# Causal attention and a top-8-of-64 expert layer with residual sum

A Trainium2 kernel in raw Bass, and a series of changes to it. Each change is traced through the code, then its result is given.

The kernel normalises 1024 tokens and runs causal attention in eight blocks of head group and query half, together with a feed-forward layer that sends every token to 8 of 64 experts. `attention_order` and `expert_order` build one unit list; PE makes scores, `pv` products and expert matmuls in PSUM banks, ACT does exponentials and evacuations, DVE does maxima, routing and sums, and Pool makes constants, zeroes future keys and issues the indirect DMAs. The SP queue loads expert rows and weights in quads of four tiles through a ring of four buffers, and places the negated maxima into `qT`. Counting semaphores order the engines: a producer raises one per unit, and a consumer waits for a count that covers its unit before it reads or overwrites.

## The inputs

The reference program's inputs, by name, type and shape:

~~~text
L0_attn_x: float32 [1, 1024, 256]
L0_attn_wq: float32 [256, 256]
L0_attn_wk: float32 [256, 256]
L0_attn_wv: float32 [256, 256]
L0_attn_wo: float32 [256, 256]
L0_ffn_gate_weight: float32 [64, 256]
L0_ffn_w_gate: float32 [64, 256, 96]
L0_ffn_w_up: float32 [64, 256, 96]
L0_ffn_w_down: float32 [64, 96, 256]
~~~

## The kernel

This version passes the check below. Parts that the changes do not touch are left out, as marked.

~~~python
import math
from contextlib import ExitStack
import concourse.bass as bass
from concourse import mybir
F32 = mybir.dt.float32
F32R = mybir.dt.float32r
BF16 = mybir.dt.bfloat16
I32 = mybir.dt.int32
U32 = mybir.dt.uint32
ALU = mybir.AluOpType
ACT = mybir.ActivationFunctionType
AX = mybir.AxisListType
P = 128
N = 1024
D = 256
NT = N // P
DC = D // P
H = 16
DK = D // H
HG = 4
G = H // HG
VW = 32
E = 64
K = 8
I = 96
ROW = 320
EXP, DEST, WGT = D, D + K, D + 2 * K
LROW = D + 3 * K
W_ROW = DC * 2 * I + D
MASKED = -1.0e30
TAKEN = -3.0e38
EPS = 1e-5
LN_BATCHES = (0, 2, 5, NT)
PAIRS = N * K
EG = 4
QUADS = E // EG
XT = P // EG
SPARE_TILES = (2,) + 7 * (1,) + 8 * (0,)
SPARES = [(q, s) for q in range(QUADS) for s in range(SPARE_TILES[q])]
CAP = P + XT * max(SPARE_TILES)
RING = 4
NB = 2 * EG
LEFT_QUADS = 16
LEFTS = EG * LEFT_QUADS
Q_ROW = EG * W_ROW + (EG + 1) * LROW
BOUNDED = "the tables are made with first slots clamped to PAIRS and experts to E - 1"
B_BANKS, PV_BANKS, A_BANKS = (0, 1, 2), (3, 4), (5, 6, 7)
T_BANKS, GU_BANKS, DOWN_BANKS, LATE_A_BANKS = (0, 1), (2, 3), (4, 5), (6, 7)
HALF = N // 2
CT = NT // 2
BLOCKS = ((0, 0), (1, 0), (2, 0), (0, 1), (1, 1), (2, 1), (3, 0), (3, 1))
AHEAD = 26
NEG_LAG = 2
LAG = 2
DOWN_LAG = 2
P_SLOTS = 4
RANK_STEP, WEIGHT_STEP, SCATTER_STEP, SORT_STEP = 0, 1, 2, 4
SCATTER_UNITS = 100
TILE_STEPS = (8, 10, 12, 13, 14, 16)
EARLY_BLOCKS = 6
SUM_STEPS = (40, 42, 43, 45, 46, 47, 48, 49)
NEGMAX_QUADS = (10,)
SUM_LAG = 2
LATE_POST_STEP, POST_STEP, OUT_STEP = 38, 43, 45
SLOT_ROWS = VW
def spares_until(q):
    return sum(SPARE_TILES[:max(q, 0)])
def cap(q):
    return P + XT * SPARE_TILES[q]
def a_units(i):
    width = (i + 1) * P
    return [(0, width)] if width <= 512 else [(0, 512), (512, width - 512)]
def key_tiles(c):
    return list(range((c + 1) * CT))
B_STEPS = [(g, c, kt) for g, c in BLOCKS for kt in key_tiles(c)]
def first_step(m):
    return B_STEPS.index(BLOCKS[m] + (0,))
def last_step(m):
    return first_step(m) + len(key_tiles(BLOCKS[m][1])) - 1
def queries(s):
    g, c, kt = B_STEPS[s]
    return max(kt * P - c * HALF, 0), HALF
def on_diagonal(s):
    g, c, kt = B_STEPS[s]
    return kt >= c * CT
def attention_order():
    stream = []
    for m, (g, c) in enumerate(BLOCKS):
        units = [("max", g, i, j, u) for i in range(c * CT, (c + 1) * CT) for u in range(len(a_units(i)))
                 for j in range(HG)]
        lag = 0 if m == 1 else NEG_LAG
        if m:
            units.insert(lag, ("neg",) + BLOCKS[m - 1])
        stream += units
    stream.append(("neg",) + BLOCKS[-1])
    first = stream.index(("neg",) + BLOCKS[0]) + 1
    for t in range(NT):
        stream.insert(first + t, ("choose", t))
    for t in range(NT):
        stream.insert(3 * t + 2, ("v", t))
    order, taken = [], 0
    def ahead(count):
        nonlocal taken
        while stream and (taken < count or stream[0][0] != "max"):
            order.append(stream.pop(0))
            taken += order[-1][0] == "max"
    def others(s):
        here = []
# ... lines 109 to 129 left out
        return here
    def steps(first, end):
        for s in range(first, end + LAG):
            extra = others(s)
            if s < end:
                for j in range(HG):
                    n = s * HG + j
                    ahead(AHEAD + n + min(max(n - 32, 0) // 1, 16))
                    order.append(("b", s, j))
                    if j == HG - 1 and s >= first + LAG:
                        order.append(("pv", s - LAG))
                    if j % 2 == 1 or s == end - 1:
                        order.extend(extra[:1])
                        extra = extra[1:]
                order.extend(extra)
            else:
                order.append(("pv", s - LAG))
                order.extend(extra)
    middle = first_step(EARLY_BLOCKS)
# ... lines 149 to 158 left out
def expert_order(late_stream):
    order = [("begin",), ("T", "tile", 0), ("T", "tile", 1)]
    order += [("T", "spare", i) for i in range(SPARE_TILES[0])]
    for n in range(E + DOWN_LAG):
        q, j = divmod(n, EG)
        if n < E:
            order.append(("GU", n))
        if n + 2 < E:
            order.append(("T", "tile", n + 2))
        if j == 2:
            order += [("T", "spare", i) for i in range(spares_until(q + 1), spares_until(q + 2))]
        if n < E:
            order.append(("hidden", n))
            if n % 2 == 0:
                order += late_stream[:2]
                late_stream = late_stream[2:]
        if n >= DOWN_LAG:
            order.append(("D", "tile", n - DOWN_LAG))
        if j == 1 and q:
            order += [("D", "spare", i) for i in range(spares_until(q - 1), spares_until(q))]
    assert not late_stream
    order.append(("leftovers",))
    return order
def wait_turn(eng, semaphore, value):
    if not isinstance(value, int) or value > 0:
        eng.wait_ge(semaphore, value)
def build(nc, x, cos, sin, w_in, w_out, w_gu, w_down, out):
    ctx = ExitStack()
    with ctx:
        def sb(name, shape, dt=F32):
            return ctx.enter_context(nc.sbuf_tensor(name, shape, dt))
        def sem(name):
            return ctx.enter_context(nc.semaphore(name))
        def dram(name, shape, dt=F32):
            return nc.dram_tensor(name, shape, dt).ap()
        WIN = 3 * D + E
        slots = dram("slots", [PAIRS + CAP, ROW])
        y_all = dram("y_all", [PAIRS + (NB + 2) * P, D])
        x_sb = sb("x_sb", [P, NT, D])
        rows = sb("rows", [P, NT, ROW])
        w_out_sb = sb("w_out_sb", [P, DC, D])
        ident = sb("ident", [P, P])
        ones = sb("ones", [P, P])
        ones_b = sb("ones_b", [P, P], BF16)
        zero_b = sb("zero_b", [P, P], BF16)
        before_b = sb("before_b", [P, P], BF16)
        mask_qk = sb("mask_qk", [P, 512], BF16)
        zero = sb("zero", [P, ROW])
        part = sb("part", [P, 1])
        stats = sb("stats", [P, NT, 6])
        moments = sb("moments", [P, NT, 2])
        rstd = sb("rstd", [P, NT])
        var_eps = sb("var_eps", [P, NT])
        minus_half = sb("minus_half", [P, NT])
        v_aug = sb("v_aug", [P, NT, H, VW])
        qT = sb("qT", [P, G, N])
# ... lines 215 to 268 left out
        def part_of(flat, n, width, rows_=P):
            return flat[0:rows_, n * width:(n + 1) * width]
        att_flat = att[:, :, :].rearrange("p t d -> p (t d)")
        probs_flat = probs[:, :, :, :].rearrange("p a h n -> p (a h n)")
        attT = rows[:, :, :].rearrange("p t r -> p (t r)")[:, 0:DC * N].rearrange("p (c n) -> p c n", c=DC)
        def region(flat, first, *dims):
            names = " ".join("abcd"[:len(dims)])
            sizes = {n: d for n, d in zip("abcd", dims)}
            return flat[:, first:first + math.prod(dims)].rearrange(f"p ({names}) -> p {names}", **sizes)
# ... lines 278 to 292 left out
        def front_sb(name, shape, dt=F32):
            return front.enter_context(nc.sbuf_tensor(name, shape, dt))
# ... lines 295 to 306 left out
        def spare_rows(i):
            q, s = SPARES[i]
            return xg_more[:, 0, :] if s else xg[q % RING][:, EG, :]
        def row_loads(q):
            return 16 * sum(EG * (1 + SPARE_TILES[r]) for r in range(q % RING, q + 1, RING))
        def weight_loads(q):
            return 16 * EG * (q // RING + 1)
        y_in = [region(ring[t // EG], t % EG * K * D, K, D) for t in range(NT)]
        ps = ctx.enter_context(nc.psum_tensor("ps", [P, 8, 512], F32))
# ... lines 316 to 337 left out
        s_qT = sem("queries_ready")
        s_kT = sem("keys_ready")
        s_ap = sem("a_unit_made")
        s_ad = sem("a_unit_used")
        s_mx = sem("maxima_ready")
        s_neg = sem("negmax_ready")
        s_negd = [sem(f"negmax_placed{m}") for m in range(len(BLOCKS))]
        s_bp = sem("scores_made")
        s_be = sem("probs_ready")
        s_sel = sem("future_keys_zeroed")
        s_pv = sem("pv_done")
        s_acc = sem("att_out")
        s_att = sem("att_normalised")
        s_chosen = sem("chosen_ready")
        s_d = sem("top_differences")
        s_e = sem("top_exponentials")
        s_route = sem("rows_complete")
        s_top = sem("top_values")
        s_sloti = sem("slot_numbers")
# ... lines 357 to 373 left out
        s_wrx = [sem(f"spare_written{u}") for u in range(2)]
        s_yl = [sem(f"results_loaded{t}") for t in range(NT)]
        s_sum = sem("results_summed")
        s_xy = sem("residual_added")
        s_sorted = sem("ranks_spread")
        s_turn = sem("tile_may_be_written")
        s_last = sem("last_tiles_projected")
        s_added = sem("last_tiles_added")
        s_out = sem("stored")
        CONSTS = 12
        order = attention_order()
        a_order = [unit for unit in order if unit[0] in ("max", "neg", "total", "ranks", "sorted", "table", "post", "att", "out",
                                                         "att_first", "att_second")]
        a_no = {unit: n for n, unit in enumerate(a_order)}
        first_expert, last_expert = order.index(("begin",)), order.index(("leftovers",))
        early_units = sum(unit in a_no for unit in order[:first_expert])
        late_units = early_units + sum(unit in a_no for unit in order[first_expert:last_expert])
        fixed = {("post", len(BLOCKS) - 1): B_BANKS[0], ("att_second",): B_BANKS[1]}
        a_banks, a_before, a_last = [], [], {}
# ... lines 393 to 397 left out
        def a_bank(unit):
            return ps[:, a_banks[a_no[unit]], :]
# ... lines 400 to 405 left out
        TILES = len(t_order)
        assert TILES == len(d_order) == E + len(SPARES)
        def of_quad(numbers, q):
            if q < 0:
                return 0
            return 1 + max([numbers["tile", n] for n in range(EG * q, EG * (q + 1))]
                           + [numbers["spare", i] for i in range(spares_until(q), spares_until(q + 1))])
        def head(tile, g, j, first, width):
            return tile[j * SLOT_ROWS:(j + 1) * SLOT_ROWS, g, first:first + width]
        assert [a_no["att_first",] - a_no["out", t] for t in (CT - 2, CT - 1)] == [2, 1]
        def last_out(t):
            return ps[:, out_banks[t - CT], 0:D]
        block = ctx.enter_context(nc.Block())
        @block.sync
        def _(sp):
# ... lines 421 to 428 left out
            def zero_spare_slots():
                for r in range(0, CAP, XT):
                    sp.dma_start(slots[PAIRS + r:PAIRS + r + XT, :], zero[0:XT, :]).then_inc(s_zeroed, 16)
            def place_negmax(g, c):
                sp.wait_ge(s_neg, BLOCKS.index((g, c)) + 1)
                sp.dma_start(qT[DK::SLOT_ROWS, g, c * HALF:(c + 1) * HALF],
                             neg[:, g % 2, c, :]).then_inc(s_negd[BLOCKS.index((g, c))], 16)
            sp.wait_ge(s_zero, 1)
            zero_spare_slots()
            for g, c in BLOCKS[:EARLY_BLOCKS]:
                place_negmax(g, c)
            def quad_values(q):
                _, v = nc.values_load_multi_w_load_instructions(
                    main_row[0:1, 2 * q * EG:2 * (q + 1) * EG], engines=[mybir.EngineType.SP],
                    min_val=0, max_val=PAIRS, skip_runtime_bounds_check_because=BOUNDED)
                return v
            def load_rows(q, v):
                b = q % RING
                if q >= RING:
                    sp.wait_ge(s_T, of_quad(t_no, q - RING))
                    sp.wait_ge(s_meta, q - RING + 1)
                for j in range(EG):
                    sp.dma_start(xg[b][:, j, :], slots[bass.ds(v[2 * j], P), 0:LROW]).then_inc(s_xg[b], 16)
                    for i in range(spares_until(q), spares_until(q + 1)):
                        first = P + XT * SPARES[i][1]
                        sp.dma_start(spare_rows(i)[j * XT:(j + 1) * XT, :],
                                     slots[first:PAIRS + CAP, :][bass.ds(v[2 * j], XT), 0:LROW]).then_inc(s_xg[b], 16)
            def load_weights(q, v):
                b = q % RING
                if q >= RING:
                    sp.wait_ge(s_gu, EG * (q - RING + 1))
                for j in range(EG):
# ... lines 461 to 463 left out
                    if q < RING:
                        sp.dma_start(w_all[b][0:I, j, DC * 2 * I:W_ROW],
                                     w_down[bass.ds(expert, 1), :, :].rearrange("a i d -> (a i) d")).then_inc(s_wd[b], 16)
            def load_quad(q):
                v = quad_values(q)
                load_rows(q, v)
                load_weights(q, v)
# ... lines 471 to 473 left out
                if q == RING // 2:
                    sp.wait_ge(s_vlog, NT)
                    sp.wait_ge(s_qkT, NT)
                load_weights(q, quad_values(q))
            sp.wait_ge(s_zeroed, 16 * (CAP // XT))
            sp.wait_ge(s_scat, 16 * NT * K)
            for q in range(RING):
                load_rows(q, quad_values(q))
            for q in range(RING, QUADS):
                load_quad(q)
                if q == NEGMAX_QUADS[0]:
                    place_negmax(3, 0)
            place_negmax(3, 1)
            def left_loads(s):
                b = QUADS % RING
                _, v = nc.values_load_multi_w_load_instructions(
                    left_row[0:1, bass.ds(s * (2 * EG), 2 * EG)], engines=[mybir.EngineType.SP],
                    min_val=0, max_val=PAIRS, skip_runtime_bounds_check_because=BOUNDED)
                sp.wait_ge(s_meta, QUADS - RING + 1)
                if isinstance(s, int):
                    sp.wait_ge(s_dn, of_quad(d_no, QUADS - RING))
                else:
                    sp.wait_ge(s_dn, s * EG + TILES)
# ... lines 497 to 510 left out
            for u in range(NB):
                done = 16 * (E // NB)
                sp.wait_ge(s_wr[u], more * 16 + done if u < EG else done)
            for u in range(2):
                sp.wait_ge(s_wrx[u], 16 * len(SPARES[u::2]))
            for t in range(NT):
                sp.dma_start(y_in[t], y_all[0:PAIRS, :].rearrange("(t p k) d -> t p k d", p=P, k=K)[t]).then_inc(s_yl[t], 16)
            for t in range(NT):
                if t < CT:
                    sp.wait_ge(s_ad, a_no[("out", t)] + 1)
                else:
                    sp.wait_ge(s_added, t - CT + 1)
                sp.dma_start(out.rearrange("(t p) d -> t p d", p=P)[t], x_sb[:, t, :]).then_inc(s_out, 16)
            sp.wait_ge(s_out, 16 * NT)
        @block.gpsimd
        def _(pool):
            chained = [0]
            def link(ins):
                chained[0] += 1
                ins.then_inc(s_pchain, 1)
                pool.wait_ge(s_pchain, chained[0])
            link(pool.memset(ident[:, :], 0.0))
            pool.affine_select(out=ident[:, :], in_=ident[:, :], compare_op=ALU.not_equal, fill=1.0, base=0,
                               pattern=[[-1, P]], channel_multiplier=1).then_inc(s_ident, 1)
            pool.memset(zero[:, :], 0.0).then_inc(s_zero, 1)
            pool.memset(ones[:, :], 1.0).then_inc(s_zero, 1)
            link(pool.memset(minus_half[:, :], -0.5))
            pool.memset(rows[:, :, LROW:ROW], 0.0).then_inc(s_zero, 1)
            link(pool.memset(qk_rot[:, :, :, DK:SLOT_ROWS], 0.0))
            pool.memset(qk_rot[:, :, H:2 * H, DK:DK + 1], 1.0).then_inc(s_pad, 1)
            for lo, hi in zip(LN_BATCHES, LN_BATCHES[1:]):
                pool.wait_ge(s_var, hi)
                pool.tensor_tensor(rstd[:, lo:hi], var_eps[:, lo:hi], minus_half[:, lo:hi], ALU.pow).then_inc(s_rstd, 1)
            pool.wait_ge(s_rstd, len(LN_BATCHES) - 1)
            def constants(n):
                if n == 0:
                    pool.memset(ones_b[:, :], 1.0).then_inc(s_const, 1)
                    pool.memset(zero_b[:, :], 0.0).then_inc(s_const, 1)
                if n == 1:
                    link(pool.memset(before_b[:, :], 1.0))
                    pool.affine_select(out=before_b[:, :], in_=before_b[:, :], compare_op=ALU.is_gt, fill=0.0, base=0,
                                       pattern=[[1, P]], channel_multiplier=-1).then_inc(s_const, 1)
                if n == 3:
                    link(pool.memset(mask_qk[:, :], 0.0))
                    pool.affine_select(out=mask_qk[:, :], in_=mask_qk[:, :], compare_op=ALU.is_ge, fill=MASKED,
                                       base=HALF - P, pattern=[[-1, HALF]], channel_multiplier=1).then_inc(s_const, 1)
                if n == 4:
                    pool.iota(rows[:, :, DEST:DEST + K], [[K * P, NT], [1, K]], base=0, channel_multiplier=K,
                              allow_small_or_imprecise_dtypes=True).then_inc(s_const, 1)
                    pool.iota(part[:, :], [[0, 1]], base=0, channel_multiplier=1,
                              allow_small_or_imprecise_dtypes=True).then_inc(s_const, 1)
                if n == 6:
                    pool.iota(trash[:, :, 0:EG], [[EG * P, 2], [P, EG]], base=PAIRS, channel_multiplier=1,
                              allow_small_or_imprecise_dtypes=True).then_inc(s_const, 1)
                    pool.iota(trash[:, :, EG], [[P, 2]], base=PAIRS + NB * P, channel_multiplier=1,
                              allow_small_or_imprecise_dtypes=True).then_inc(s_const, 1)
                if n == 6:
                    pool.iota(numbers[:, :], [[1, E]], base=0, channel_multiplier=0,
                              allow_small_or_imprecise_dtypes=True).then_inc(s_const, 1)
                    pool.memset(caps[:, 0:EG], float(cap(0))).then_inc(s_const, 1)
                    wide = EG * sum(n > 0 for n in SPARE_TILES)
                    link(pool.memset(caps[:, EG:wide], float(P + XT)))
                    pool.memset(caps[:, wide:E], float(P)).then_inc(s_const, 1)
                if n == 5:
                    link(pool.memset(v_aug[:, :, :, DK:VW], 0.0))
                    pool.memset(v_aug[:, :, :, DK:DK + 1], 1.0).then_inc(s_const, 1)
            def by_head(flat):
                return flat.rearrange("p (h c) -> p h c", c=DK)
            for t in range(NT):
                pool.wait_ge(s_rope, 3 * (t + 1))
                if t >= 2:
                    pool.wait_ge(s_qkT, t - 1)
                pool.tensor_tensor(qk_rot[:, t % 2, :, 0:DK], by_head(rope_c[:, t % 2, :]), by_head(rope_s[:, t % 2, :]),
                                   ALU.add).then_inc(s_rot, 1)
                constants(t)
            def scatter(t, k):
                pool.indirect_dma_start(slots[:, :], bass.IndirectOffsetOnAxis(ap=slot_i[:, t, k:k + 1], axis=0),
                                        rows[:, t, :], None).then_inc(s_scat, 16)
            def select(s):
                lo, hi = queries(s)
                diagonal = probs[:, s % P_SLOTS, :, lo:lo + P]
                pool.wait_ge(s_be, HG * (s + 1))
                pool.affine_select(out=diagonal, in_=diagonal, compare_op=ALU.is_ge, fill=0.0, base=0,
                                   pattern=[[0, HG], [1, P]], channel_multiplier=-1).then_inc(s_sel, 1)
            pairs = [(t, k) for t in range(NT) for k in range(K)]
            for s in range(SCATTER_STEP):
                select(s)
            pool.wait_ge(s_route, 1)
            pool.wait_ge(s_zero, 3)
            pool.wait_ge(s_sloti, 1)
            units = [HG * SCATTER_STEP + 1 + SCATTER_UNITS * n // len(pairs) for n in range(len(pairs))]
            for s in range(SCATTER_STEP, first_step(EARLY_BLOCKS)):
                for n in range(HG * s + 1, HG * s + HG + 1):
                    for t, k in pairs[units.index(n):units.index(n) + units.count(n)] if n in units else []:
                        pool.wait_ge(s_be, n)
                        scatter(t, k)
                if on_diagonal(s):
                    select(s)
            pool.wait_ge(s_table, 2)
            more = pool.value_load(steps_i[0:1, 0:1], min_val=0, max_val=LEFT_QUADS)
            def write(n):
                q, j = divmod(n, EG)
                pool.wait_ge(s_meta, q + 1)
                pool.wait_ge(s_y, d_no["tile", n] + 1)
                u, dest = n % NB, dst[:, q % RING, j:j + 1]
                pool.indirect_dma_start(y_all[:, :], bass.IndirectOffsetOnAxis(ap=dest, axis=0),
                                        y_sb[:, u, :], None).then_inc(s_wr[u], 16)
# ... lines 618 to 628 left out
            def left(s):
                for j in range(EG):
                    pool.wait_ge(s_meta, s + QUADS + 1)
                    pool.wait_ge(s_y, s * EG + TILES + j + 1)
                    pool.sem_inc(s_turn, 1)
                    pool.indirect_dma_start(y_all[:, :], bass.IndirectOffsetOnAxis(ap=dst_left[:, j:j + 1], axis=0),
                                            y_sb[:, j, :], None).then_inc(s_wr[j], 16)
            with pool.If(more >= 1):
                left(0)
                with pool.If(more >= 2):
                    with pool.Fori(1, LEFT_QUADS) as s:
                        with pool.If(s < more):
                            left(s)
            def add_residual(t):
                pool.wait_ge(s_sum, t + 1)
                pool.tensor_tensor(x_sb[:, t, :], x_sb[:, t, :], y_in[t][:, 0, :], ALU.add).then_inc(s_xy, 1)
            added = 0
            for s in range(first_step(EARLY_BLOCKS), len(B_STEPS)):
                while added < NT and SUM_STEPS[added] <= s - SUM_LAG:
                    add_residual(added)
                    added += 1
                if on_diagonal(s):
                    select(s)
            for t in range(added, NT):
                add_residual(t)
        @block.scalar
        def _(act):
            act.dma_start(cos_sb[:, :, :], cos).then_inc(s_rope_tab, 16)
            act.dma_start(sin_sb[:, :, :], sin).then_inc(s_rope_tab, 16)
            def xT_out(t):
                act.wait_ge(s_xT, t + 1)
                act.activation(xnT[:, :, t * P:(t + 1) * P],
                               ps[:, t % 2, 0:DC * P].rearrange("p (c n) -> p c n", n=P), ACT.Copy).then_inc(s_xTe, 1)
            def v_out(t):
                act.wait_ge(s_projv, t + 1)
                act.activation(v_aug[:, t, :, 0:DK], ps[:, t % 2, 0:D].rearrange("p (h c) -> p h c", c=DK), ACT.Copy)
                act.activation(logits[:, t, :], ps[:, t % 2, D:D + E], ACT.Copy).then_inc(s_vlog, 1)
            def q_out(t):
                act.wait_ge(s_qkT, t + 1)
                act.activation(qT[:, :, t * P:(t + 1) * P], ps[:, 4 + t % 2, :].rearrange("p (g n) -> p g n", n=P),
                               ACT.Copy).then_inc(s_qT, 1)
# ... lines 670 to 678 left out
            def exps(s, j):
                if s >= P_SLOTS and j == 0:
                    act.wait_ge(s_pv, s - P_SLOTS + 1)
                lo, hi = queries(s)
                n = s * HG + j
                act.wait_ge(s_bp, n + 1)
                act.activation(probs[:, s % P_SLOTS, j, lo:hi], ps[:, B_BANKS[n % len(B_BANKS)], lo:hi],
                               ACT.Exp, scale=DK ** -0.5).then_inc(s_be, 1)
            def att_out(m):
                act.wait_ge(s_pv, last_step(m) + 1)
                if m >= 2:
                    act.wait_ge(s_ap, a_no[("post", m - 2)] + 1)
                act.activation(att_raw[:, m % 2, :], ps[:, PV_BANKS[m % 2], :], ACT.Copy).then_inc(s_acc, 1)
            def blocks(first, end):
                for s in range(first, end + LAG):
                    for j in range(HG):
# ... lines 695 to 703 left out
            def tanh(n, b, width):
                act.wait_ge(s_gu, n + 1)
                wait_turn(act, s_sg, n - 1)
                act.activation(th[:, b, 0:width], ps[0:I, GU_BANKS[b], 0:width], ACT.Tanh, scale=0.5).then_inc(s_th, 1)
            def result(number, b, y, weight, s_written, written):
                act.wait_ge(s_dn, number + 1)
                wait_turn(act, s_written, 16 * written)
                act.activation(y, ps[:, DOWN_BANKS[b], 0:D], ACT.Copy, scale=weight).then_inc(s_y, 1)
            def tile_result(n):
                q, j = divmod(n, EG)
                number = d_no["tile", n]
                act.wait_ge(s_meta, q + 1)
                result(number, number % 2, y_sb[:, n % NB, :], w_slot[:, q % RING, j:j + 1], s_wr[n % NB], n // NB)
            def spare_result(i):
                q, s = SPARES[i]
                number = d_no["spare", i]
                result(number, number % 2, y_x[:, i % 2, :], w_slot[:, q % RING, EG + s:EG + s + 1], s_wrx[i % 2], i // 2)
            def rows_out(number, b, n, xT):
                act.wait_ge(s_T, number + 1)
                wait_turn(act, s_gu, n - 3)
                act.activation(xT, ps[:, T_BANKS[b], 0:DC * P].rearrange("p (c n) -> p c n", c=DC),
                               ACT.Copy).then_inc(s_Te, 1)
            def tile_rows_out(n):
                q, j = divmod(n, EG)
                number = t_no["tile", n]
                rows_out(number, number % 2, n, xgT[:, q % 2, j, :, 0:P])
# ... lines 730 to 748 left out
            more = act.value_load(steps_i[0:1, 0:1], min_val=0, max_val=LEFT_QUADS)
            act.wait_ge(s_pv, last_step(EARLY_BLOCKS - 1) + 1)
            for unit in order[first_expert:last_expert]:
                if unit[0] == "GU":
# ... lines 753 to 764 left out
            def left(s):
                for j in range(EG):
                    rows_out(s * EG + TILES + j, (TILES + j) % 2, s * EG + E + j, xgT[:, 0, j, :, 0:P])
                for j in range(EG):
                    tanh(s * EG + E + j, j % 2, P)
                    act.wait_ge(s_meta, s + QUADS + 1)
                    result(s * EG + TILES + j, (TILES + j) % 2, y_sb[:, j, :], w_left[:, j:j + 1], s_wr[j], s + E // NB)
            with act.If(more >= 1):
# ... lines 773 to 779 left out
        def _(pe):
# ... lines 781 to 825 left out
            qk_transpose(NT - 1)
            pe.wait_ge(s_const, CONSTS)
            pe.wait_ge(s_qT, NT)
            pe.wait_ge(s_kT, NT)
            def a_free(unit):
                if a_before[a_no[unit]] >= 0:
                    pe.wait_ge(s_ad, a_before[a_no[unit]] + 1)
                return a_bank(unit)
            def max_scores(g, i, j, u):
                lo, width = a_units(i)[u]
                bank = a_free(("max", g, i, j, u))
                pe.matmul(bank[:, 0:width], head(qT, g, j, i * P, P), head(kT, g, j, lo, width),
                          start=True, stop=True).then_inc(s_ap, 1)
            def neg_transpose(g, c):
                bank = a_free(("neg", g, c))
                if c == 1:
                    pe.wait_ge(s_mx, g + 1)
                else:
                    pe.wait_ge(s_ad, a_no[("max", g, CT - 1, HG - 1, 0)] + 1)
                pe.transpose(bank[0:HG * CT, 0:P], mx[:, g % 2, c, :, :].rearrange("p h i -> p (h i)"),
                             ident[:, :]).then_inc(s_ap, 1)
# ... lines 847 to 854 left out
            def sorted_columns():
                bank = a_free(("sorted",))
                pe.wait_ge(s_sorted, 1)
                pe.matmul(bank[:, 0:3 * E], ones[0:E, :], by_rank[:, :, :].rearrange("p a b -> p (a b)"),
                          start=True, stop=True).then_inc(s_ap, 1)
            def ranks():
                bank = a_free(("ranks",))
# ... lines 862 to 866 left out
            def scores(s, j):
# ... lines 868 to 870 left out
                if j == 0 and kt == 0:
                    pe.wait_ge(s_negd[BLOCKS.index((g, c))], 16)
                if n == 0:
                    pe.wait_ge(s_vlog, NT)
                if n >= len(B_BANKS):
                    pe.wait_ge(s_be, n - len(B_BANKS) + 1)
                bank = ps[:, B_BANKS[n % len(B_BANKS)], :]
                last = pe.matmul(bank[:, lo:hi], head(kT, g, j, kt * P, P), head(qT, g, j, c * HALF + lo, hi - lo),
                                 start=True, stop=True, skip_group_check=True)
                last.then_inc(s_bp, 1)
            def pv(s):
                g, c, kt = B_STEPS[s]
                m = BLOCKS.index((g, c))
                lo, hi = queries(s)
                pe.wait_ge(s_be, HG * (s + 1))
                if on_diagonal(s):
                    pe.wait_ge(s_sel, sum(on_diagonal(r) for r in range(s + 1)))
                if kt == 0 and m >= 2:
                    pe.wait_ge(s_acc, m - 1)
                for j in range(HG):
                    last = pe.matmul(ps[VW * j:VW * (j + 1), PV_BANKS[m % 2], lo:hi], v_aug[:, kt, g * HG + j, :],
                                     probs[:, s % P_SLOTS, j, lo:hi], start=(kt == 0), stop=True, skip_group_check=True)
                last.then_inc(s_pv, 1)
            def post(m):
                if m == EARLY_BLOCKS - 1:
                    pe.wait_ge(s_y, pe_more * EG + TILES)
# ... lines 897 to 901 left out
            def spread_columns():
                bank = a_free(("table",))
                pe.wait_ge(s_spread, 1)
                pe.matmul(bank[:, 0:3 * P], ones[:, :], spread[:, :, :].rearrange("p a b -> p (a b)"),
                          start=True, stop=True).then_inc(s_ap, 1)
            def att_transpose(t):
                bank = a_free(("att", t))
                pe.wait_ge(s_att, BLOCKS.index((G - 1, t // CT)) + 1)
                for c in range(DC):
                    last = pe.transpose(bank[:, c * P:(c + 1) * P], att[:, t, c * P:(c + 1) * P], ident[:, :])
                last.then_inc(s_ap, 1)
# ... lines 913 to 919 left out
            def att_transpose_first():
                bank = a_free(("att_first",))
                for t in range(CT, NT):
                    last = pe.transpose(bank[:, (t - CT) * P:(t - CT + 1) * P], att[:, t, 0:P], ident[:, :])
                last.then_inc(s_ap, 1)
            def project_first(t):
                if t == CT:
                    pe.wait_ge(s_ad, a_no[("att_first",)] + 1)
                    pe.wait_ge(s_acc, len(BLOCKS) - 1)
                pe.matmul(last_out(t), attT[:, 0, t * P:(t + 1) * P], w_out_sb[:, 0, :], start=True, stop=False,
                          skip_group_check=True)
            def att_transpose_second():
                bank = a_free(("att_second",))
                pe.wait_ge(s_att, len(BLOCKS))
                for t in range(CT, NT):
                    last = pe.transpose(bank[:, (t - CT) * P:(t - CT + 1) * P], att[:, t, P:2 * P], ident[:, :])
                last.then_inc(s_ap, 1)
            def project_second(t):
                pe.wait_ge(s_ad, a_no[("att_second",)] + 1)
                pe.matmul(last_out(t), attT[:, 1, t * P:(t + 1) * P], w_out_sb[:, 1, :], start=False, stop=True,
                          skip_group_check=True).then_inc(s_last, 1)
            def transpose_rows(number, b, rows_):
                wait_turn(pe, s_Te, number - 1)
                for c in range(DC):
                    last = pe.transpose(ps[:, T_BANKS[b], c * P:(c + 1) * P], rows_[:, c * P:(c + 1) * P], ident[:, :])
                last.then_inc(s_T, 1)
# ... lines 946 to 954 left out
            def down(number, n, u, b, w_of):
                pe.wait_ge(s_h, n + 1)
                wait_turn(pe, s_y, number - 1)
                pe.matmul(ps[:, DOWN_BANKS[b], 0:D], hh[:, u, 0:P], w_of[0:I, DC * 2 * I:W_ROW],
                          start=True, stop=True).then_inc(s_dn, 1)
            def tile_gate_up(n):
                q, j = divmod(n, EG)
# ... lines 962 to 965 left out
            def tile_transpose(kind, n):
                q = n // EG if kind == "tile" else SPARES[n][0]
                pe.wait_ge(s_xg[q % RING], row_loads(q))
                number = t_no[kind, n]
                transpose_rows(number, number % 2, xg[q % RING][:, n % EG, :] if kind == "tile" else spare_rows(n))
            def tile_down(kind, n):
                number = d_no[kind, n]
                if number == 0:
                    pe.wait_ge(s_acc, EARLY_BLOCKS)
                    pe.wait_ge(s_ad, early_units)
                if kind == "tile":
# ... lines 977 to 998 left out
            def left(s):
                b = QUADS % RING
                pe.wait_ge(s_xg[b], s * (16 * EG) + row_loads(QUADS - RING) + 16 * EG)
                for j in range(EG):
                    transpose_rows(s * EG + TILES + j, (TILES + j) % 2, xg[b][:, j, :])
                pe.wait_ge(s_wt[b], s * (16 * EG) + weight_loads(QUADS))
                pe.wait_ge(s_wd[b], s * (16 * EG) + weight_loads(QUADS))
                for j in range(EG):
                    gate_up(s * EG + E + j, j % 2, s * EG + TILES + j + 1, w_all[b][:, j, :], xgT[:, 0, j], P)
                    if j:
                        down(s * EG + TILES + j - 1, s * EG + E + j - 1, j - 1, (TILES + j - 1) % 2, w_all[b][:, j - 1, :])
                j = EG - 1
                down(s * EG + TILES + j, s * EG + E + j, j, (TILES + j) % 2, w_all[b][:, j, :])
# ... lines 1012 to 1021 left out
        def _(dve):
            chained = [0]
            def link(ins):
                chained[0] += 1
                ins.then_inc(s_vchain, 1)
                dve.wait_ge(s_vchain, chained[0])
            def measure(t):
                dve.wait_ge(s_x[t], 16)
                link(dve.bn_stats(stats[:, t, :], x_sb[:, t, :]))
                link(dve.bn_aggr(moments[:, t, :], stats[:, t, :]))
                dve.tensor_scalar(var_eps[:, t:t + 1], moments[:, t, 1:2], EPS, None, ALU.add).then_inc(s_var, 1)
            def normalise(t):
                dve.wait_ge(s_rstd, sum(t >= border for border in LN_BATCHES))
                dve.tensor_scalar(rows[:, t, 0:D], x_sb[:, t, :], moments[:, t, 0:1], rstd[:, t:t + 1],
                                  ALU.subtract, ALU.mult).then_inc(s_xn, 1)
# ... lines 1037 to 1042 left out
                def table(tab):
                    return tab[:, t, :].rearrange("p (a c) -> p a c", a=1).to_broadcast([P, heads, DK])
# ... lines 1045 to 1049 left out
            def k_out(t):
                dve.wait_ge(s_qkT, t + 1)
                dve.tensor_copy(kT[:, :, t * P:(t + 1) * P],
                                ps[:, 6 + t % 2, :].rearrange("p (g n) -> p g n", n=P)).then_inc(s_kT, 1)
# ... lines 1054 to 1066 left out
            k_out(NT - 1)
            dve.wait_ge(s_const, CONSTS)
            def top(t):
                dve.max(top_v[:, t, :], logits[:, t, :]).then_inc(s_top, 1)
            def choose(t):
                if t == 0:
# ... lines 1073 to 1127 left out
            def use_sorted():
                unit = ("sorted",)
                dve.wait_ge(s_ap, a_no[unit] + 1)
                link(dve.tensor_copy(pos[:, :, :], a_bank(unit)[:, 0:3 * E].rearrange("p (a e) -> p a e", a=3)))
                dve.sem_inc(s_ad, 1)
            base_pos, exp_pos, cnt_pos = (pos[:, a, :] for a in range(3))
            def of_quads(values):
                return values.rearrange("p (q j) -> p q j", j=EG)
# ... lines 1136 to 1199 left out
            def use_max(g, i, j, u):
# ... lines 1201 to 1204 left out
                if lo + width == (i + 1) * P:
                    dve.tensor_tensor_reduce(bank, bank, mask_qk[:, HALF - width:HALF], 1.0, TAKEN, ALU.add, ALU.max,
                                             mx[:, g % 2, i // CT, j, i % CT:i % CT + 1]).then_inc(s_ad, 1)
                else:
                    dve.reduce_max(mx_low[:, g % 2, j, i % CT:i % CT + 1], bank, AX.X).then_inc(s_ad, 1)
                if (i, j, u) == (NT - 1, HG - 1, len(a_units(i)) - 1):
                    dve.wait_ge(s_ad, a_no[unit] + 1)
                    dve.tensor_tensor(mx[:, g % 2, 1, :, :], mx[:, g % 2, 1, :, :], mx_low[:, g % 2, :, :],
                                      ALU.max).then_inc(s_mx, 1)
            def use_neg(g, c):
                unit = ("neg", g, c)
                dve.wait_ge(s_ap, a_no[unit] + 1)
                bank = a_bank(unit)[0:HG * CT, 0:P]
                dve.tensor_scalar(neg[:, g % 2, c, :], bank, -1.0, None, ALU.mult).then_inc(s_neg, 1)
                dve.wait_ge(s_neg, BLOCKS.index((g, c)) + 1)
                dve.sem_inc(s_ad, 1)
            def use_post(m):
# ... lines 1222 to 1245 left out
            def use_att_half(c):
                unit = ("att_second",) if c else ("att_first",)
                dve.wait_ge(s_ap, a_no[unit] + 1)
                dve.tensor_copy(attT[:, c, HALF:N], a_bank(unit)).then_inc(s_ad, 1)
            def add_last(t):
                dve.wait_ge(s_last, t - CT + 1)
                dve.wait_ge(s_xy, t + 1)
                dve.tensor_tensor(x_sb[:, t, :], last_out(t), x_sb[:, t, :], ALU.add).then_inc(s_added, 1)
            def tiles(n):
                (main_tables, tile_counts, tile_ranges, tile_experts, tile_columns)[n]()
            chain = [0]
            def chained_meta(ins):
                chain[0] += 1
                ins.then_inc(s_mchain, 1)
# ... lines 1260 to 1321 left out
                def left(s):
                    b = QUADS % RING
                    left_rows = xg[b][:, 0:EG, :]
                    dve.wait_ge(s_xg[b], s * (16 * EG) + row_loads(QUADS - RING) + 16 * EG)
                    dve.wait_ge(s_y, s * EG + TILES)
                    destinations(left_rows, 0, EG, left_exp[:, bass.ds(s * EG, EG)], 0)
                    dve.wait_ge(s_mchain, s * 5 + metas + 1)
                    destinations(left_rows, 0, EG, None, 1)
                    dve.wait_ge(s_mchain, s * 5 + metas + 3)
                    chained_meta(dve.tensor_reduce(w_left[:, :], is_exp[:, 2, 0:EG, :], AX.X, ALU.add))
                    chained_meta(dve.tensor_reduce(dst_f[:, 0:EG], is_exp[:, 1, 0:EG, :], AX.X, ALU.add))
                    dve.wait_ge(s_mchain, s * 5 + metas + 5)
                    for j in range(EG):
                        dve.wait_ge(s_wr[j], s * 16 + 16 * (E // NB))
                    dve.tensor_tensor(dst_left[:, :], dst_f[:, 0:EG], left_out[:, bass.ds(s * EG, EG)], ALU.max).then_inc(s_meta, 1)
                    for j in range(EG):
                        n = s * EG + E + j
                        hidden(n, j, j % 2, s * EG + TILES - EG + j + 1, P)
# ... lines 1340 to 1357 left out
def kernel(**inputs):
# ... lines 1359 to 1365 left out
    sin = np.repeat(np.sin(ang), 2, axis=1).astype(f32) * np.tile(np.array([-1, 1], f32), DK // 2)
    def by_tile(a):
        return np.ascontiguousarray(a.reshape(NT, P, DK).transpose(1, 0, 2))
# ... lines 1369 to 1378 left out
    args = [nc.dram_tensor(k, v.shape, mybir.dt.from_np(v.dtype), kind="ExternalInput").ap() for k, v in arrays.items()]
    out = nc.dram_tensor("out", (N, D), F32, kind="ExternalOutput").ap()
# ... lines 1381 to 1384 left out
~~~

## The check

Each version is built for the chip and then run in the instruction-level simulator with its race detector on. The run must end, and the outputs must be finite and agree with the reference within bounds. A version can fail by a data race (a PSUM bank conflict among them), a semaphore race, a deadlock, NaN or inf, wrong values, a read of memory that it has not written, or a refusal by the build. The simulator fills memory that was never written with NaN and refuses most reads of bytes that still belong to an earlier tile.

## Change 1, to the kernel above

~~~diff
--- before.py
+++ after.py
@@ -49,7 +49,7 @@
 HALF = N // 2
 CT = NT // 2
 BLOCKS = ((0, 0), (1, 0), (2, 0), (0, 1), (1, 1), (2, 1), (3, 0), (3, 1))
-AHEAD = 26
+AHEAD = 24
 NEG_LAG = 2
 LAG = 2
 DOWN_LAG = 2
@@ -60,7 +60,6 @@
 EARLY_BLOCKS = 6
 SUM_STEPS = (40, 42, 43, 45, 46, 47, 48, 49)
 NEGMAX_QUADS = (10,)
-SUM_LAG = 2
 LATE_POST_STEP, POST_STEP, OUT_STEP = 38, 43, 45
 SLOT_ROWS = VW
 def spares_until(q):
@@ -86,8 +85,8 @@
 def attention_order():
     stream = []
     for m, (g, c) in enumerate(BLOCKS):
-        units = [("max", g, i, j, u) for i in range(c * CT, (c + 1) * CT) for u in range(len(a_units(i)))
-                 for j in range(HG)]
+        units = [("max", g, i, j, u) for i in range(c * CT, (c + 1) * CT) for j in range(HG)
+                 for u in range(len(a_units(i)))]
         lag = 0 if m == 1 else NEG_LAG
         if m:
             units.insert(lag, ("neg",) + BLOCKS[m - 1])
@@ -199,9 +198,11 @@
         w_out_sb = sb("w_out_sb", [P, DC, D])
         ident = sb("ident", [P, P])
         ones = sb("ones", [P, P])
+        ident_b = sb("ident_b", [P, P], BF16)
         ones_b = sb("ones_b", [P, P], BF16)
         zero_b = sb("zero_b", [P, P], BF16)
         before_b = sb("before_b", [P, P], BF16)
+        mask_kq = sb("mask_kq", [P, P], BF16)
         mask_qk = sb("mask_qk", [P, 512], BF16)
         zero = sb("zero", [P, ROW])
         part = sb("part", [P, 1])
@@ -344,7 +345,6 @@
         s_negd = [sem(f"negmax_placed{m}") for m in range(len(BLOCKS))]
         s_bp = sem("scores_made")
         s_be = sem("probs_ready")
-        s_sel = sem("future_keys_zeroed")
         s_pv = sem("pv_done")
         s_acc = sem("att_out")
         s_att = sem("att_normalised")
@@ -380,7 +380,7 @@
         s_last = sem("last_tiles_projected")
         s_added = sem("last_tiles_added")
         s_out = sem("stored")
-        CONSTS = 12
+        CONSTS = 14
         order = attention_order()
         a_order = [unit for unit in order if unit[0] in ("max", "neg", "total", "ranks", "sorted", "table", "post", "att", "out",
                                                          "att_first", "att_second")]
@@ -544,11 +544,18 @@
             pool.wait_ge(s_rstd, len(LN_BATCHES) - 1)
             def constants(n):
                 if n == 0:
+                    link(pool.memset(ident_b[:, :], 0.0))
+                    pool.affine_select(out=ident_b[:, :], in_=ident_b[:, :], compare_op=ALU.not_equal, fill=1.0, base=0,
+                                       pattern=[[-1, P]], channel_multiplier=1).then_inc(s_const, 1)
                     pool.memset(ones_b[:, :], 1.0).then_inc(s_const, 1)
                     pool.memset(zero_b[:, :], 0.0).then_inc(s_const, 1)
                 if n == 1:
                     link(pool.memset(before_b[:, :], 1.0))
                     pool.affine_select(out=before_b[:, :], in_=before_b[:, :], compare_op=ALU.is_gt, fill=0.0, base=0,
+                                       pattern=[[1, P]], channel_multiplier=-1).then_inc(s_const, 1)
+                if n == 2:
+                    link(pool.memset(mask_kq[:, :], 0.0))
+                    pool.affine_select(out=mask_kq[:, :], in_=mask_kq[:, :], compare_op=ALU.is_ge, fill=MASKED, base=0,
                                        pattern=[[1, P]], channel_multiplier=-1).then_inc(s_const, 1)
                 if n == 3:
                     link(pool.memset(mask_qk[:, :], 0.0))
@@ -586,26 +593,13 @@
             def scatter(t, k):
                 pool.indirect_dma_start(slots[:, :], bass.IndirectOffsetOnAxis(ap=slot_i[:, t, k:k + 1], axis=0),
                                         rows[:, t, :], None).then_inc(s_scat, 16)
-            def select(s):
-                lo, hi = queries(s)
-                diagonal = probs[:, s % P_SLOTS, :, lo:lo + P]
-                pool.wait_ge(s_be, HG * (s + 1))
-                pool.affine_select(out=diagonal, in_=diagonal, compare_op=ALU.is_ge, fill=0.0, base=0,
-                                   pattern=[[0, HG], [1, P]], channel_multiplier=-1).then_inc(s_sel, 1)
             pairs = [(t, k) for t in range(NT) for k in range(K)]
-            for s in range(SCATTER_STEP):
-                select(s)
             pool.wait_ge(s_route, 1)
             pool.wait_ge(s_zero, 3)
             pool.wait_ge(s_sloti, 1)
-            units = [HG * SCATTER_STEP + 1 + SCATTER_UNITS * n // len(pairs) for n in range(len(pairs))]
-            for s in range(SCATTER_STEP, first_step(EARLY_BLOCKS)):
-                for n in range(HG * s + 1, HG * s + HG + 1):
-                    for t, k in pairs[units.index(n):units.index(n) + units.count(n)] if n in units else []:
-                        pool.wait_ge(s_be, n)
-                        scatter(t, k)
-                if on_diagonal(s):
-                    select(s)
+            for n, (t, k) in enumerate(pairs):
+                pool.wait_ge(s_be, HG * SCATTER_STEP + 1 + SCATTER_UNITS * n // len(pairs))
+                scatter(t, k)
             pool.wait_ge(s_table, 2)
             more = pool.value_load(steps_i[0:1, 0:1], min_val=0, max_val=LEFT_QUADS)
             def write(n):
@@ -639,18 +633,9 @@
                     with pool.Fori(1, LEFT_QUADS) as s:
                         with pool.If(s < more):
                             left(s)
-            def add_residual(t):
+            for t in range(NT):
                 pool.wait_ge(s_sum, t + 1)
                 pool.tensor_tensor(x_sb[:, t, :], x_sb[:, t, :], y_in[t][:, 0, :], ALU.add).then_inc(s_xy, 1)
-            added = 0
-            for s in range(first_step(EARLY_BLOCKS), len(B_STEPS)):
-                while added < NT and SUM_STEPS[added] <= s - SUM_LAG:
-                    add_residual(added)
-                    added += 1
-                if on_diagonal(s):
-                    select(s)
-            for t in range(added, NT):
-                add_residual(t)
         @block.scalar
         def _(act):
             act.dma_start(cos_sb[:, :, :], cos).then_inc(s_rope_tab, 16)
@@ -877,14 +862,15 @@
                 bank = ps[:, B_BANKS[n % len(B_BANKS)], :]
                 last = pe.matmul(bank[:, lo:hi], head(kT, g, j, kt * P, P), head(qT, g, j, c * HALF + lo, hi - lo),
                                  start=True, stop=True, skip_group_check=True)
+                if on_diagonal(s):
+                    last = pe.matmul(bank[:, lo:lo + P], ident_b[:, :], mask_kq[:, :], start=False, stop=True,
+                                     skip_group_check=True)
                 last.then_inc(s_bp, 1)
             def pv(s):
                 g, c, kt = B_STEPS[s]
                 m = BLOCKS.index((g, c))
                 lo, hi = queries(s)
                 pe.wait_ge(s_be, HG * (s + 1))
-                if on_diagonal(s):
-                    pe.wait_ge(s_sel, sum(on_diagonal(r) for r in range(s + 1)))
                 if kt == 0 and m >= 2:
                     pe.wait_ge(s_acc, m - 1)
                 for j in range(HG):
~~~

The change replaces the Pool engine's zeroing of future keys in `probs` by a second matmul in `scores` that adds `mask_kq`, drops `s_sel`, reorders the max units and lowers `AHEAD`. Two things are to be checked: whether the `start=False` matmul adds the mask to the finished scores before `s_bp` rises, and whether `CONSTS` equals the increments of `s_const` that `constants` makes.

On a diagonal step the score matmul, `start=True`, writes `bank[:, lo:hi]`; the mask matmul, `start=False`, writes `bank[:, lo:lo + P]` of the same bank, with lo at most 384 and hi 512. The Trainium skill's PSUM page says that a matmul without the first flag adds where the bit is set, and the score matmul has set those columns. Matmuls complete in program order, and `last` now names the mask matmul, so `s_bp` rises once per score, after the addition. `exps` awaits n + 1, and exp of a key masked by -1e30 is 0.

`constants` raises `s_const` 3 times at n = 0, once each at 1, 2, 3 and 5, twice at 4 and 5 times at 6: 14, equal to `CONSTS`, which PE awaits before any score. `link` raises `s_pchain` instead.

With `AHEAD` at 24, block 5 opens at n = 112 with a target of 24 + 112 + 16 = 152 max units, and `("neg", 2, 1)` follows the 144th, the last before the experts; blocks 1 to 4 open with a margin of six. In a second-half block the last max unit stays `(7, 3, 1)`, on which `use_max` closes the block; in a first-half block it stays `(3, 3, 0)`, which `neg_transpose` awaits.

Verdict: it passes the check.

Result: the version passed the check.

## Change 2, on top of change 1

~~~diff
--- before.py
+++ after.py
@@ -135,7 +135,7 @@
                     n = s * HG + j
                     ahead(AHEAD + n + min(max(n - 32, 0) // 1, 16))
                     order.append(("b", s, j))
-                    if j == HG - 1 and s >= first + LAG:
+                    if j == 1 and s >= first + LAG:
                         order.append(("pv", s - LAG))
                     if j % 2 == 1 or s == end - 1:
                         order.extend(extra[:1])
@@ -168,9 +168,8 @@
             order += [("T", "spare", i) for i in range(spares_until(q + 1), spares_until(q + 2))]
         if n < E:
             order.append(("hidden", n))
-            if n % 2 == 0:
-                order += late_stream[:2]
-                late_stream = late_stream[2:]
+            order += late_stream[:1]
+            late_stream = late_stream[1:]
         if n >= DOWN_LAG:
             order.append(("D", "tile", n - DOWN_LAG))
         if j == 1 and q:
@@ -345,6 +344,7 @@
         s_negd = [sem(f"negmax_placed{m}") for m in range(len(BLOCKS))]
         s_bp = sem("scores_made")
         s_be = sem("probs_ready")
+        s_sel = sem("future_keys_zeroed")
         s_pv = sem("pv_done")
         s_acc = sem("att_out")
         s_att = sem("att_normalised")
~~~

The change issues `pv` after the second score of a step instead of the fourth, takes one unit of `late_stream` per expert tile instead of two per second tile, and declares `s_sel`. Two things are to be checked: whether the `s_be` count that `pv` awaits depends only on scores issued earlier, and whether `late_stream` places `("neg", 3, 0)` early enough for `place_negmax`.

At step s, `pv(s - LAG)` now stands behind score n = 4s + 1 and awaits `s_be` of HG * (s - 1), which covers the exponentials of steps up to s - 2. PE has issued scores for those steps and six more. ACT needs `s_pv` of s - 5 for step s - 2, and those products went out on PE at step s - 4 or earlier. Score 4s + 1 itself awaits `s_be` of 4s - 1, reaching into step s - 1, whose slot in `probs` needs products up to s - 5 only. Each of these waits points to work issued earlier, and the `s_acc` wait at key tile 0 of block m asks for block m - 2.

Unit k of `late_stream` now leaves at expert tile k instead of 2 * (k // 2), at most one tile later; 64 tiles still take 64 units. Block 5's scores need `("neg", 2, 1)` before the experts; in `late_stream` 16 max units of block 6 and two of block 7 stand before `("neg", 3, 0)`, so it leaves at tile 18. SP reaches `place_negmax(3, 0)` after quad 10, having awaited `s_gu` of 28. The declared `s_sel` has no printed wait or increment.

Verdict: it passes the check.

Result: the version passed the check.

## Change 3, on top of change 2

~~~diff
--- before.py
+++ after.py
@@ -344,7 +344,6 @@
         s_negd = [sem(f"negmax_placed{m}") for m in range(len(BLOCKS))]
         s_bp = sem("scores_made")
         s_be = sem("probs_ready")
-        s_sel = sem("future_keys_zeroed")
         s_pv = sem("pv_done")
         s_acc = sem("att_out")
         s_att = sem("att_normalised")
@@ -380,7 +379,7 @@
         s_last = sem("last_tiles_projected")
         s_added = sem("last_tiles_added")
         s_out = sem("stored")
-        CONSTS = 14
+        CONSTS = 12
         order = attention_order()
         a_order = [unit for unit in order if unit[0] in ("max", "neg", "total", "ranks", "sorted", "table", "post", "att", "out",
                                                          "att_first", "att_second")]
@@ -544,9 +543,6 @@
             pool.wait_ge(s_rstd, len(LN_BATCHES) - 1)
             def constants(n):
                 if n == 0:
-                    link(pool.memset(ident_b[:, :], 0.0))
-                    pool.affine_select(out=ident_b[:, :], in_=ident_b[:, :], compare_op=ALU.not_equal, fill=1.0, base=0,
-                                       pattern=[[-1, P]], channel_multiplier=1).then_inc(s_const, 1)
                     pool.memset(ones_b[:, :], 1.0).then_inc(s_const, 1)
                     pool.memset(zero_b[:, :], 0.0).then_inc(s_const, 1)
                 if n == 1:
~~~

The change deletes the declaration of `s_sel`, lowers `CONSTS` from 14 to 12, and removes from `constants` the memset and `affine_select` on `ident_b`. Two things are to be checked: whether a wait on `s_const` for `CONSTS` covers every constant read after it, and whether `ident_b` holds the identity when the mask matmul in `scores` reads it.

`constants` now raises `s_const` twice at n = 0, once each at 1, 2, 3 and 5, twice at 4 and 5 times at 6: 13 in all, while `CONSTS` is 12. The twelfth comes from `caps[:, 0:EG]`; the memsets of `caps[:, EG:wide]` and `caps[:, wide:E]` follow it in Pool's stream. A wait for 12 therefore does not cover columns 4 to 63 of `caps`. `mask_kq` is the fourth increment and is covered.

`ident_b` is still declared by `sb("ident_b", [P, P], BF16)`, and its memset and `affine_select` were its only printed writers. Its reader remains: in `scores`, under `on_diagonal(s)`, the mask matmul takes `ident_b[:, :]` as stationary operand. Step 0 is group 0, half 0, key tile 0, and 0 >= 0 makes it diagonal, so the first score already reads it. Its waits on `s_negd`, `s_vlog` and `s_const` order other data and supply no writer.

The missing identity is met in any timing. PE reads SBUF bytes that nothing has written.

Verdict: it reads memory that it has not written, or goes out of bounds.

Result: the version read memory that it had not written, or went out of bounds.

~~~text
RuntimeError: Attempt to read data for sbuf tensor ident_b (id: 11) accessed memory that's uninitialized
~~~
